# A change to a kernel

A Trainium2 kernel in Tile. Each change is traced through the code before it is run; then its result is given, and at the end why.

## The inputs

The reference program's inputs, by name, type and shape:

~~~text
L0_attn_x: float32 [2, 2048, 256]
L0_attn_Wq: float32 [256, 256]
L0_attn_bq: float32 [256]
L0_attn_Wk: float32 [256, 256]
L0_attn_bk: float32 [256]
L0_attn_Wv: float32 [256, 256]
L0_attn_bv: float32 [256]
L0_attn_Wo: float32 [256, 256]
L0_attn_bo: float32 [256]
L0_attn_rel_bias: float32 [32, 16]
L0_attn_W1: float32 [256, 256]
L0_attn_b1: float32 [256]
L0_attn_W2: float32 [256, 256]
L0_attn_b2: float32 [256]
L0_ffn_q_node_w: float32 [15, 256]
L0_ffn_q_node_b: float32 [15]
L0_ffn_q_w1: float32 [16, 256, 64]
L0_ffn_q_b1: float32 [16, 64]
L0_ffn_q_w2: float32 [16, 64, 256]
L0_ffn_q_b2: float32 [16, 256]
L0_ffn_k_node_w: float32 [15, 256]
L0_ffn_k_node_b: float32 [15]
L0_ffn_k_w1: float32 [16, 256, 64]
L0_ffn_k_b1: float32 [16, 64]
L0_ffn_k_w2: float32 [16, 64, 256]
L0_ffn_k_b2: float32 [16, 256]
L0_ffn_v_node_w: float32 [15, 256]
L0_ffn_v_node_b: float32 [15]
L0_ffn_v_w1: float32 [16, 256, 64]
L0_ffn_v_b1: float32 [16, 64]
L0_ffn_v_w2: float32 [16, 64, 256]
L0_ffn_v_b2: float32 [16, 256]
~~~

## The kernel

This version passes the check below. Parts that the changes do not touch are left out, as marked.

~~~python
from contextlib import ExitStack, nullcontext
import numpy as np
import concourse.bass as bass
from concourse import mybir
F32 = mybir.dt.float32
F32R = mybir.dt.float32r
BF = mybir.dt.bfloat16
U32 = mybir.dt.uint32
AF = mybir.ActivationFunctionType
ALU = mybir.AluOpType
AX = mybir.AxisListType
DRAM = bass.MemoryType.DRAM
PSUM = bass.MemoryType.PSUM
P = 128
S = 2048
D = 256
NB = 16
NF = 3
NL = 16
NN = 15
TS = 64
NT = 48
NOV = NT - NL
SL = NT * TS
NU = NT // 4
W1C = 132
WC = W1C + D
WB = 4
VA = 17
FK, FV, FQ = 0, 1, 2
LEAD = 3
NWARM = 16
VT = 14.3
SA = ((2.5, 5.5), (5.5, 9), (9, 13.5))
SC = ((6, 8.6), (8.6, 11.4), (11.4, 14.1))
ORDER = ((FK, FV, FQ), (FK, FQ, FV))
class Net:
    def __init__(self, tc, ctx, I, out):
        self.tc, self.nc, self.I, self.out = tc, tc.nc, I, out
        pool = lambda n, b, **k: ctx.enter_context(tc.tile_pool(name=n, bufs=b, **k))
        self.const = pool("const", 1)
        self.sb = pool("sb", 2)
        self.ps = pool("ps", 2, space=PSUM)
        self.dr = pool("dr", 1, space=DRAM)
        self.st = [dict() for _ in range(2)]
        self.gates, self.wdma = [], None
        dd = lambda n, s, dt=F32: self.dr.tile(s, dt, name=n)
# ... lines 48 to 54 left out
    def at(self, t):
        self.tc.cur_priority = int(t)
    def k4(self, name):
        return self.sb.tile([P, 1024], F32, name=name, tag="k4", bufs=22)
    def psT(self, name="psT", tag="A"):
        if tag == "M":
            return self.psM(name)[:, :512]
        return self.ps.tile([P, 512], F32, name=name, tag="A", bufs=4)
    def psM(self, name="psM"):
        return self.ps.tile([P, 1024], F32, name=name, tag="M", bufs=2)
    def prob(self):
        k = self.bign % 6 * 1024
        self.bign += 1
        return self.big[:, k : k + 1024]
    def row(self, name, shape=(P, D)):
        return self.sb.tile(list(shape), F32, name=name, tag="row", bufs=10)
    def setup(self):
        nc, I, c = self.nc, self.I, self.const
        def load(name, shape, src, eng=None):
            t = c.tile(shape, F32, name=name)
            (eng or nc.sync).dma_start(t, src)
            return t
        self.ident = load("ident", [P, P], I["ident"])
        self.nwT = load("nwT", [P, 2, NF * NN], I["node_wT"].rearrange("(c p) n -> p c n", p=P))
        nb = load("nb", [P, NF * NN], I["node_b"].broadcast_to((P, NF * NN)))
        self.nnb = c.tile([P, NF * NN], F32, name="nnb")
        nc.vector.tensor_scalar(self.nnb, nb, -1.0, None, ALU.mult)
        self.iot = load("iot", [P, 64], I["iot"])
        tri32 = load("tri32", [P, P], I["tri"])
        self.tri = c.tile([P, P], BF, name="trib")
        nc.vector.tensor_copy(self.tri, tri32)
        self.onesb = c.tile([P, P], BF, name="onesb")
        nc.vector.memset(self.onesb, 1.0)
        warm = self.row("warm").bitcast(BF)
        nc.vector.memset(warm, 0.0)
        ps = self.psT("warm")
        for k in range(NWARM):
            nc.tensor.matmul(ps, warm[:, :P], warm, start=True, stop=True)
        self.wbase = load("wbase", [P, NF * NOV], I["wbase"])
        self.ilts = load("ilts", [P, NF * NL], I["ilts"])
        self.mhalf = c.tile([P, 16], F32, name="mhalf")
        nc.vector.memset(self.mhalf, -0.5)
        self.hid = []
        for k in range(4):
            h = c.tile([P, P], F32, name=f"hid{k}")
            nc.vector.memset(h[64:P, :], 0.0)
            nc.vector.memset(h[64:65, :], 1.0)
            self.hid.append(h)
        self.hidn = 0
        self.wb = []
        for k in range(WB):
            w = c.tile([P, 2, WC], F32, name=f"wb{k}")
            nc.gpsimd.memset(w[64:P, :, W1C:], 0.0)
            self.wb.append(w)
        self.big = c.tile([P, NL * WC], F32, name="big")
        self.wr = self.big.rearrange("p (l d) -> p l d", l=NL)
        self.bign = 0
        for k in range(0, NL, 4):
            nc.gpsimd.memset(self.wr[64:P, k : k + 4, W1C:], 0.0)
        self.wn = 0
        self.XS = [self.dr.tile([SL, D], F32, name=f"xs{k}") for k in range(3)]
        self.YS = [[self.dr.tile([SL, D], F32, name=f"ys{b}{f}") for f in range(NF)] for b in range(2)]
        self.qka = [None] * 3
    def zero_slots(self, k):
        nc = self.nc
        if k == 0:
            self.zero = self.row("zero")
            nc.gpsimd.memset(self.zero, 0.0)
        x = self.XS[k].rearrange("(a p) d -> p a d", p=P)
        m = 8
        for a in range(0, SL // P, m):
            nc.sync.dma_start(x[:, a : a + m], self.zero[:, None, :].broadcast_to((P, m, D)))
    def late_setup(self):
        nc, I, c = self.nc, self.I, self.const
        def load(name, shape, src):
            t = c.tile(shape, F32, name=name)
            nc.sync.dma_start(t, src)
            return t
        ch = "(c p) n -> p c n"
        self.WqT = load("WqT", [P, 2, D], I["WqT"].rearrange(ch, p=P))
        self.WkT = load("WkT", [P, 2, D], I["WkT"].rearrange(ch, p=P))
        self.WvT = load("WvT", [P, 2, D], I["WvT"].rearrange(ch, p=P))
        self.WoT = load("WoT", [P, 2, D], I["WoT"].rearrange(ch, p=P))
        self.bqk = load("bqk", [P, 2, 2], I["bqk"].rearrange("w (c p) -> p w c", p=P))
        self.bv = load("bv", [P, D], I["bv"].broadcast_to((P, D)))
        self.bo = load("bo", [P, D], I["bo"].broadcast_to((P, D)))
        self.b12 = load("b2", [P, D], I["b2"].broadcast_to((P, D)))
        self.rb = load("rb", [P, 2, 16], I["rb2"].broadcast_to((P, 2, 16)))
        self.far = load("far", [P, 2, P], I["farm"])
        ones = c.tile([P, 16], F32, name="ones")
        nc.vector.memset(ones, 1.0)
        zeros = c.tile([P, 16], F32, name="zeros")
        nc.vector.memset(zeros, 0.0)
        self.zrow = self.dr.tile([1, S], F32, name="zrow")
        nc.sync.dma_start(self.zrow.rearrange("o (p a) -> (o p) a", p=P), zeros)
        self.one = self.dr.tile([1, S], F32, name="oned")
        nc.sync.dma_start(self.one.rearrange("o (p a) -> (o p) a", p=P), ones)
        self.w12 = self.sb.tile([P, 4, D], F32, name="w12", tag="h4", bufs=1)
        w1, w2 = self.w12[:, 0:2], self.w12[:, 2:4]
        self.b1 = b1 = self.sb.tile([P, 2], F32, name="b1", tag="b1", bufs=1)
# ... lines 155 to 158 left out
        self.W12 = c.tile([P, 2, D], F32, name="W12")
        for m in range(2):
            ps = self.psT("psw", "bg")
            for k in range(2):
                nc.tensor.matmul(ps[:, :D], w1[:, k, m * P : (m + 1) * P], w2[:, k, :], start=k == 0, stop=k == 1)
            nc.vector.tensor_copy(self.W12[:, m, :], ps[:, :D])
            yield
        ps = self.psT("psw", "bg")
        for k in range(2):
            nc.tensor.matmul(ps[:, :D], b1[:, k : k + 1].broadcast_to((P, P)), w2[:, k, :], start=k == 0, stop=k == 1)
        nc.vector.tensor_tensor(self.b12, ps[:, :D], self.b12, ALU.add)
        yield
    def behind(self):
        return self.tc.issue_after(self.wdma.ins) if self.wdma else nullcontext()
    def pool(self, m):
        if self.gates:
            self.gates[1] = m.ins
    def stats(self, x, mv):
        st = self.sb.tile([P, 6], F32, name="bnst", tag="bnst", bufs=3)
        self.nc.vector.bn_stats(st, x)
        self.nc.vector.bn_aggr(mv, st)
    def rstd(self, mv, n, eps):
        r = self.sb.tile([P, n], F32, name="rstd", tag=f"rstd{n}", bufs=5)
        v = self.sb.tile([P, n], F32, name="veps", tag=f"veps{n}", bufs=5)
        self.nc.vector.tensor_scalar(v, mv, eps, None, ALU.add)
        self.pool(self.nc.gpsimd.tensor_tensor(r, v, self.mhalf[:, :n], ALU.pow))
        return r
    def route_load(self, b, g, src):
        st = self.st[b]
        xt = self.k4("xn").rearrange("p (i d) -> p i d", i=4)
        st.setdefault("xn", [None] * 4)[g] = xt
        with self.behind():
            self.nc.sync.dma_start(xt, src[g * 512 : (g + 1) * 512].rearrange("(i p) d -> p i d", p=P))
    def layer_norm(self, x, mv, r, share):
        nc = self.nc
        for i in range(4):
            if i == 3 and share == "act":
                nm = self.sb.tile([P, 1], F32, name="nmean", tag="nmean", bufs=5)
                nc.vector.tensor_scalar(nm, mv[:, i, 0:1], -1.0, None, ALU.mult)
                nc.scalar.activation(x[:, i], x[:, i], AF.Identity, bias=nm)
                nc.scalar.activation(x[:, i], x[:, i], AF.Copy, scale=r[:, i : i + 1])
                continue
            (nc.gpsimd if i == 3 and share else nc.vector).tensor_scalar(
                x[:, i], x[:, i], mv[:, i, 0:1], r[:, i : i + 1], ALU.subtract, ALU.mult
            )
            if i < 2:
                yield
    def route_group(self, b, g, tag="bg", share=True):
        nc = self.nc
        st = self.st[b]
        if g == 0:
            st["bits"] = self.sb.tile([P, NB, NF * NN], BF, name="bits", tag="bits", bufs=1)
        xt = st["xn"][g]
        mv = self.sb.tile([P, 4, 2], F32, name="mv", tag="mv4", bufs=5)
# ... lines 213 to 217 left out
        yield
        yield from self.layer_norm(xt, mv, r, share)
        xT = self.k4("xT").rearrange("p (c t) -> p c t", c=2)
        for c in range(2):
            yield
            pt = self.psT("ptr", tag)
            for i in range(4):
                nc.tensor.transpose(pt[:, i * P : (i + 1) * P], xt[:, i, c * P : (c + 1) * P], self.ident)
            nc.scalar.copy(xT[:, c, :], pt)
        yield
        sc = self.psT("psc", "bg")
        for i in range(4):
            for c in range(2):
                nc.tensor.matmul(
                    sc[:, i * 64 : i * 64 + NF * NN], xT[:, c, i * P : (i + 1) * P], self.nwT[:, c, :],
                    start=c == 0, stop=c == 1,
                )
        nc.vector.tensor_tensor(
            st["bits"][:, 4 * g : 4 * g + 4, :],
            sc[:, :256].rearrange("p (i n) -> p i n", i=4)[:, :, : NF * NN],
            self.nnb[:, None, :].broadcast_to((P, 4, NF * NN)),
            ALU.is_ge,
        )
    def route_sort(self, b, f0=0, f1=NF):
        nc, v = self.nc, self.nc.vector
        st = self.st[b]
        n = f1 - f0
        G = NB * n
        bits = st["bits"].rearrange("p i (f n) -> p i f n", f=NF)[:, :, f0:f1]
        def shape(t, s):
            k = "abc"[: len(s) - 1]
            pat = "p (%s) -> p %s" % (" ".join(k), " ".join(k))
            return t[:, : int(np.prod(s[1:]))].rearrange(pat, **dict(zip(k, s[1:])))
        def T(name, s, dt=F32, bufs=1):
            m = int(np.prod(s[1:])) * NF // n
            return shape(self.sb.tile([P, m], dt, name=name, tag=name, bufs=bufs), s)
        def R(n, s):
            return shape(self.k4(n), s)
        cur = None
        for lev in range(4):
            w = 1 << lev
            nx = T(f"oh{lev}", [P, G, 2 * w], BF)
            n4 = nx.rearrange("p (i f) (w t) -> p i f w t", f=n, t=2)
            bl = bits[:, :, :, w - 1 : 2 * w - 1]
            if lev == 0:
                v.tensor_copy(n4[:, :, :, :, 1], bl)
                v.tensor_scalar(n4[:, :, :, :, 0], bl, -1.0, 1.0, ALU.mult, ALU.add)
            else:
                c4 = cur.rearrange("p (i f) w -> p i f w", f=n)
                v.tensor_tensor(n4[:, :, :, :, 1], c4, bl, ALU.mult)
                v.tensor_tensor(n4[:, :, :, :, 0], c4, n4[:, :, :, :, 1], ALU.subtract)
            cur = nx
            yield
        oh = cur.rearrange("p g l -> p (g l)")
        W = n * NL
        e01 = self.k4("ex").bitcast(BF)
        e01 = [e01[:, 1024 * k : 1024 * k + NB * W] for k in range(2)]
        ex = e01[0]
        v.memset(ex[:, :W], 0.0)
        v.tensor_copy(ex[:, W:], oh[:, : (NB - 1) * W])
        for k in range(4):
            s = W << k
            e2 = e01[(k + 1) % 2]
            v.tensor_copy(e2[:, :s], ex[:, :s])
            v.tensor_tensor(e2[:, s:], ex[:, s:], ex[:, : NB * W - s], ALU.add)
            ex = e2
            yield
        rk = R("rk", [P, NB, W])
        for lo in (0, NB * W // 2):
            ps = self.psT("psr", "bg")
            hi = lo + NB * W // 2
            nc.tensor.matmul(ps[:, : NB * W // 2], self.tri, oh[:, lo:hi], start=True, stop=False)
            nc.tensor.matmul(ps[:, : NB * W // 2], self.onesb, ex[:, lo:hi], start=False, stop=True)
            nc.scalar.copy(rk.rearrange("p i w -> p (i w)")[:, lo:hi], ps[:, : NB * W // 2])
            yield
        psn = self.psT("psn", "bg")
        nc.tensor.matmul(psn[:, :W], self.onesb, ex[:, (NB - 1) * W :], start=True, stop=False)
        nc.tensor.matmul(psn[:, :W], self.onesb, oh[:, (NB - 1) * W :], start=False, stop=True)
        yield
        cnt = T("cnt", [P, W])
        v.tensor_copy(cnt, psn[:, :W])
        yield
        il = self.iot[:, 16:32]
        v.tensor_scalar(cnt, cnt, -(TS + 1) / 2, 1 / TS, ALU.add, ALU.mult)
        v.tensor_scalar(cnt, cnt, 12582912.0, None, ALU.add)
        oc = T("oc", [P, n, NL])
        v.tensor_scalar(oc.rearrange("p f l -> p (f l)"), cnt, -12582912.0, 0.0, ALU.add, ALU.max)
        yield
        inc = T("inc0", [P, n, NL])
        v.tensor_copy(inc, oc)
        for k in range(4):
            s = 1 << k
            i2 = T(f"inc{(k + 1) % 2}", [P, n, NL])
            v.tensor_copy(i2[:, :, :s], inc[:, :, :s])
            v.tensor_tensor(i2[:, :, s:], inc[:, :, s:], inc[:, :, : NL - s], ALU.add)
            inc = i2
        yield
        gl = T("gl", [P, n, NL])
        v.tensor_tensor(gl, inc, oc, ALU.subtract)
        v.tensor_tensor(gl, gl, il[:, None, :].broadcast_to((P, n, NL)), ALU.subtract)
        v.tensor_scalar(gl, gl, NL - 1.0, float(TS), ALU.add, ALU.mult)
        glx = gl.rearrange("p f l -> p (f l)")[:, None, :].broadcast_to((P, NB, W))
        yield
        t1 = R("t1", [P, NB, W])
        v.scalar_tensor_tensor(t1, rk, float(TS), glx, ALU.is_ge, ALU.mult)
        yield
        v.tensor_tensor(rk, rk, self.ilts[:, None, :W].broadcast_to((P, NB, W)), ALU.add)
        yield
        v.tensor_tensor(t1, t1, rk, ALU.add)
        yield
        v.tensor_tensor(t1.rearrange("p i w -> p (i w)"), t1.rearrange("p i w -> p (i w)"), oh, ALU.mult)
        yield
        sl = T("sl", [P, G])
        v.tensor_reduce(sl, t1.rearrange("p i (f l) -> p (i f) l", f=n), AX.X, ALU.add)
        pos = T("pos", [P, NB, n], U32, 4)
        v.tensor_copy(pos.rearrange("p i f -> p (i f)"), sl)
        for f in range(f0, f1):
            st["pos", f] = pos[:, :, f - f0 : f - f0 + 1]
        for f in range(f0, f1):
            st["ph", f] = st.get(("ph", f), 0) + 1
        yield
        lf = T("lf", [P, n * NOV])
        for f in range(n):
            le = R("le", [P, NOV, NL])
            v.tensor_tensor(
                le, inc[:, f : f + 1, :].broadcast_to((P, NOV, NL)),
                self.iot[:, 16 : 16 + NOV].unsqueeze(2).broadcast_to((P, NOV, NL)), ALU.is_le,
            )
            yield
            v.tensor_reduce(lf[:, f * NOV : (f + 1) * NOV], le, AX.X, ALU.add)
            yield
        v.tensor_scalar(lf, lf, NL - 1.0, None, ALU.min)
        v.tensor_tensor(lf, lf, self.wbase[:, f0 * NOV : f1 * NOV], ALU.add)
        wix = T("wix", [P, n * NOV // 4], U32, 4)
        l4 = lf.rearrange("p (a e) -> p e a", e=4)
        l2 = T("lf2", [P, 2, n * NOV // 4])
        for e in range(2):
            v.scalar_tensor_tensor(l2[:, e], l4[:, 2 * e + 1], 64.0, l4[:, 2 * e], ALU.mult, ALU.add)
        v.scalar_tensor_tensor(wix, l2[:, 1], 4096.0, l2[:, 0], ALU.mult, ALU.add)
        for f in range(f0, f1):
            st["wix", f] = wix[:, (f - f0) * NOV // 4 : (f - f0 + 1) * NOV // 4]
    def xs(self, b, f):
        return self.XS[ORDER[b].index(f)]
    def scatter(self, b, f, i):
        tc, st = self.tc, self.st[b]
        ws = st.setdefault(("ws", f, st["ph", f]), [])
        with ExitStack() as after:
            for g in self.gates + [m.ins for m in ws[:1]]:
                after.enter_context(tc.issue_after(g))
            m = self.nc.gpsimd.indirect_dma_start(
                out=self.xs(b, f), out_offset=bass.IndirectOffsetOnAxis(ap=st["pos", f][:, i], axis=0),
                in_=st["xn"][i // 4][:, i % 4], in_offset=None,
            )
# ... lines 371 to 374 left out
    def leaves(self, f, k):
        wt, ls, l0 = self.I["wt"], slice(k, k + 4), f * NL + k
        self.nc.sync.dma_start(self.wr[:, ls, :W1C], wt[l0 : l0 + 4, :, :W1C].rearrange("t p d -> p t d"))
        self.wdma = self.nc.sync.dma_start(self.wr[0:65, ls, W1C:], wt[l0 : l0 + 4, :65, W1C:].rearrange("t p d -> p t d"))
    def mlp(self, b, f, u, tags=("bg", "bg", "bg"), here=False):
        nc, st = self.nc, self.st[b]
        rows = slice(4 * u * TS, 4 * (u + 1) * TS)
        xs = self.sb.tile([P, 2, D], F32, name="xs", tag="xs", bufs=3)
        ld = nc.sync.dma_start(xs, self.xs(b, f)[rows].rearrange("(j p) d -> p j d", p=P))
        for m in st["ws", f, st["ph", f]]:
            info = mybir.DependencyInfo(mybir.DependencyClass.Sync, mybir.DependencyReason.DATA)
            self.tc.add_manual_dep(ld.ins, m.ins.name, info, reason="rows of every scatter")
        wt, ws, wn = self.I["wt"], [], self.wn
        for j in range(2):
            t = 4 * u + 2 * j
            if here and t < NL:
                ws.append(self.wr[:, t : t + 2])
                continue
            w = self.wb[self.wn % WB]
            self.wn += 1
            ws.append(w)
            if t < NL:
                l0 = f * NL + t
                nc.sync.dma_start(w[:, :, :W1C], wt[l0 : l0 + 2, :, :W1C].rearrange("t p d -> p t d"))
                self.wdma = nc.sync.dma_start(w[0:65, :, W1C:], wt[l0 : l0 + 2, :65, W1C:].rearrange("t p d -> p t d"))
                continue
            if j == 0:
                c = u - NL // 4
            if here and j == 0:
                lw = nc.vector.value_load(st["wix", f][0:1, c : c + 1], min_val=0, max_val=64**4 - 1)
# ... lines 405 to 407 left out
            for k in range(2):
                e = 2 * j + k
                l = lw // 64**e if e else lw
                if here:
                    nc.vector.tensor_copy(w[:, k], self.big[:, bass.ds(l % NL * WC, WC)])
                    continue
                l = l % 64 if e < 3 else l
                self.wdma = nc.sync.dma_start(w[:, k], wt[bass.ds(l, 1)].rearrange("t p d -> p (t d)"))
        yield
        pt = self.psT("pxt", tags[0])
        for j in range(2):
            for c in range(2):
                m = 2 * j + c
                nc.tensor.transpose(pt[:, m * P : (m + 1) * P], xs[:, j, c * P : (c + 1) * P], self.ident)
        xT = self.sb.tile([P, 512], F32, name="mxT", tag="mxT", bufs=2)
        nc.scalar.copy(xT, pt)
        yield
        p1 = self.psT("p1", tags[1])
        for j in range(2):
            for c in range(2):
                for k in range(2):
                    m = (4 * j + 2 * c + k) * TS
                    nc.tensor.matmul(
                        p1[64 * k : 64 * k + 64, j * TS : (j + 1) * TS], ws[j][:, k, c * 64 : c * 64 + 64], xT[:, m : m + TS],
                        start=c == 0, stop=c == 1,
                    )
        hs = [self.hid[(self.hidn + k) % 4] for k in range(2)]
        self.hidn += 2
        for j in range(2):
            for k in range(2):
                q, js = slice(64 * k, 64 * k + 64), slice(j * TS, (j + 1) * TS)
                nc.scalar.activation(hs[k][0:64, js], p1[q, js], AF.Relu, bias=ws[j][q, k, P : P + 1])
        yield
        assert self.wn - wn <= WB, "weights overwritten before their use"
        p2 = self.psT("p2", tags[2])
        for j in range(2):
            for k in range(2):
                nc.tensor.matmul(
                    p2[64 * k : 64 * k + 64, j * D : (j + 1) * D], hs[k][:, j * TS : (j + 1) * TS], ws[j][:, k, W1C:],
                    start=True, stop=True,
                )
        y = self.sb.tile([P, 2, D], F32, name="y", tag="ys", bufs=2)
        nc.scalar.copy(y.rearrange("p j d -> p (j d)"), p2)
        nc.sync.dma_start(self.YS[b][f][rows].rearrange("(j p) d -> p j d", p=P), y)
    def ungather(self, b, f, i, t):
        with ExitStack() as after:
            for g in self.gates:
                after.enter_context(self.tc.issue_after(g))
            self.gathered = self.nc.gpsimd.indirect_dma_start(
                out=t, out_offset=None, in_=self.YS[b][f],
                in_offset=bass.IndirectOffsetOnAxis(ap=self.st[b]["pos", f][:, i], axis=0),
            )
    def ffn_kst(self, b, i):
        st = self.st[b]
        if i % 4 == 0:
            st["kst", i // 4] = self.k4("kst").rearrange("p (i d) -> p i d", i=4)
        self.ungather(b, FK, i, st["kst", i // 4][:, i % 4])
    def ffn_k(self, b, i0):
        nc, st = self.nc, self.st[b]
        j = i0 // 4
        if i0 % 4 == 0:
            for n in ("kh", "kl"):
                st[n, j] = self.k4(n).bitcast(F32R).rearrange("p (c k) -> p c k", c=2)
        pt = self.psT("pkt")
        p4 = pt.rearrange("p (c i t) -> p c i t", c=2, i=2)
        for k in range(2):
# ... lines 474 to 477 left out
        kh, kl = st["kh", j][:, :, ks], st["kl", j][:, :, ks]
        nc.scalar.copy(kh, p3)
        nc.vector.tensor_tensor(kl, p3, kh.bitcast(F32), ALU.subtract)
    def ffn_vst(self, b, i):
        st = self.st[b]
        if i % 4 == 0:
            st["vst", i // 4] = self.k4("vst").rearrange("p (i d) -> p i d", i=4)
        self.ungather(b, FV, i, st["vst", i // 4][:, i % 4])
    def ffn_v(self, b, i):
        nc, st = self.nc, self.st[b]
        j = i // 4
        if i % 4 == 0:
            for n in ("vh", "vl"):
                st[n, j] = self.k4(n).bitcast(F32R).rearrange("p (i d) -> p i d", i=4)
        if ("vst", j) in st:
            vr = st["vst", j][:, i % 4]
# ... lines 494 to 498 left out
        vh, vl = st["vh", j][:, i % 4], st["vl", j][:, i % 4]
        nc.scalar.copy(vh, vr)
        nc.vector.tensor_tensor(vl, vr, vh.bitcast(F32), ALU.subtract)
    def ffn_s(self, b, i):
        nc, st = self.nc, self.st[b]
        qr = self.row("qr")
        self.ungather(b, FQ, i, qr)
        yield
        pt = self.psT("pqt", "A")
        for c in range(2):
            nc.tensor.transpose(pt[:, c * P : (c + 1) * P], qr[:, c * P : (c + 1) * P], self.ident)
        qh = self.sb.tile([P, 2, P], F32R, name="qh", tag="qh", bufs=2)
        ql = self.sb.tile([P, 2, P], F32R, name="ql", tag="ql", bufs=2)
        p3 = pt[:, :256].rearrange("p (c k) -> p c k", c=2)
        nc.scalar.copy(qh, p3)
        nc.vector.tensor_tensor(ql, p3, qh.bitcast(F32), ALU.subtract)
        terms = [(qh, c, r) for c in range(2) for r in ("kh", "kl")] + [(ql, c, "kh") for c in range(2)]
        m2 = self.sb.tile([P, 2], F32, name="m2", tag="m2", bufs=2)
        sh = []
        for h in range(2):
            yield
            ps = self.psM("s")
            for n, (q, c, r) in enumerate(terms):
                if n == 3:
                    yield
                for k in range(2):
# ... lines 525 to 527 left out
                    )
            nc.vector.tensor_reduce(m2[:, h : h + 1], ps, AX.X, ALU.max)
            sh.append(ps)
        nm = self.sb.tile([P, 1], F32, name="nm", tag="nm", bufs=2)
        nc.vector.tensor_reduce(nm, m2, AX.X, ALU.max)
        nc.vector.tensor_scalar(nm, nm, -1.0 / 16, None, ALU.mult)
        yield
        z2 = self.sb.tile([P, 2], F32, name="z2", tag="z2", bufs=3)
# ... lines 536 to 542 left out
    def ffn_o(self, b, i, src, dst):
        nc, st = self.nc, self.st[b]
# ... lines 545 to 548 left out
        def tr(g):
            tp = self.psT("ppt", "A")
            for k in range(4):
                kb = 4 * g + k
                nc.tensor.transpose(tp[:, k * P : (k + 1) * P], pr[kb // 8][:, kb % 8 * P : (kb % 8 + 1) * P], self.ident)
            ph = self.sb.tile([P, 512], F32R, name="ph", tag="ph", bufs=3)
            pl = self.sb.tile([P, 512], F32R, name="pl", tag="pl", bufs=3)
            nc.scalar.copy(ph, tp)
            nc.vector.tensor_tensor(pl, tp, ph.bitcast(F32), ALU.subtract)
            return ph, pl
        def mm(g, ph, pl):
            for k in range(4):
                kb = 4 * g + k
                for n, (p, r) in enumerate(((ph, "vh"), (ph, "vl"), (pl, "vh"))):
                    nc.tensor.matmul(
                        acc[:, :D], p[:, k * P : (k + 1) * P], st[r, g][:, k, :],
                        start=kb == 0 and n == 0, stop=kb == 15 and n == 2,
                    )
# ... lines 567 to 569 left out
        yield
        acc = self.psT("oacc", "A")
        mm(0, *a[0])
        yield
# ... lines 574 to 580 left out
        z = self.sb.tile([P, 1], F32, name="z", tag="z", bufs=2)
        nc.vector.tensor_reduce(z, z2, AX.X, ALU.add)
        nc.vector.tensor_scalar(z, z, 2.0, None, ALU.mult)
        nc.vector.reciprocal(z, z)
        o = self.row("o")
        nc.vector.scalar_tensor_tensor(o, acc[:, :D], z, xr, ALU.mult, ALU.add)
        nc.sync.dma_start(dst[i * P : (i + 1) * P], o)
    def mid_prep(self, b, g):
        nc = self.nc
        h = self.sb.tile([P, 4, D], F32, name="h", tag="h4", bufs=1)
        nc.sync.dma_start(h, self.X1[b][g * 512 : (g + 1) * 512].rearrange("(i p) d -> p i d", p=P))
        yield
        mv = self.sb.tile([P, 4, 2], F32, name="mv", tag="mv4", bufs=5)
# ... lines 594 to 598 left out
        yield
        yield from self.layer_norm(h, mv, r, False)
        hT = self.k4("hT").rearrange("p (c t) -> p c t", c=2)
        for c in range(2):
            yield
            pt = self.psT("pht", "bg")
            for i in range(4):
                nc.tensor.transpose(pt[:, i * P : (i + 1) * P], h[:, i, c * P : (c + 1) * P], self.ident)
            nc.scalar.copy(hT[:, c, :], pt)
        yield
        for i in range(4):
            nc.gpsimd.tensor_tensor(h[:, i], h[:, i], self.bo, ALU.add)
        nc.sync.dma_start(self.H[b][g * 512 : (g + 1) * 512].rearrange("(i p) d -> p i d", p=P), h)
        for w, (wt, dst) in enumerate(((self.WqT, self.QD), (self.WkT, self.KD))):
            for m in range(2):
                ps = self.psT("pqk", "bg")
                for c in range(2):
                    nc.tensor.matmul(ps, wt[:, c, m * P : (m + 1) * P], hT[:, c, :], start=c == 0, stop=c == 1)
                hi = self.sb.tile([P, 512], F32R, name="qhi", tag="xs", bufs=3)
                lo = self.sb.tile([P, 512], F32R, name="qlo", tag="ys", bufs=2)
                bias = self.bqk[:, w, m : m + 1]
                nc.scalar.activation(hi, ps, AF.Identity, bias=bias)
                nc.vector.scalar_tensor_tensor(lo, ps, bias, hi.bitcast(F32), ALU.add, ALU.subtract)
                rows = slice(m * P, (m + 1) * P)
                nc.sync.dma_start(dst[b][0, rows, g * 512 : (g + 1) * 512], hi.bitcast(F32))
                nc.sync.dma_start(dst[b][1, rows, g * 512 : (g + 1) * 512], lo.bitcast(F32))
                yield
        for i in range(4):
            ps = self.psT("pv", "bg")
            for c in range(2):
                nc.tensor.matmul(ps[:, :D], hT[:, c, i * P : (i + 1) * P], self.WvT[:, c, :], start=c == 0, stop=c == 1)
            va = self.sb.tile([P, NB, VA], F32, name="va", tag="va", bufs=2)
# ... lines 631 to 638 left out
    def head_load(self, b, h, parts=2):
        nc, st = self.nc, self.st[b]
        v = self.sb.tile([P, NB * VA + 16], F32, name="vv", tag="vv", bufs=3)
# ... lines 642 to 644 left out
        sl = (b * NB + h) % 3
# ... lines 646 to 666 left out
        st["mx", h] = self.sb.tile([P, NB, 4], F32, name="mx", tag="mx", bufs=3)[:, :, :parts]
    def head_max(self, b, h, u):
        nc, st = self.nc, self.st[b]
# ... lines 670 to 673 left out
        ps = self.psM("pmx") if w == 2 else self.psT("pmx")
# ... lines 675 to 681 left out
    def head_shift(self, b, h):
        nc, st = self.nc, self.st[b]
        qka = st["q", h]
        m = self.sb.tile([P, NB], F32, name="m16", tag="m16", bufs=2)
# ... lines 686 to 689 left out
        mr = self.sb.tile([NB, P], F32R, name="mr", tag="mr", bufs=2)
        nc.scalar.activation(mr, pm[:NB, :P], AF.Copy, scale=-1.0)
        for e in range(2):
            nc.sync.dma_start(
                qka[e][48:49].bitcast(F32).rearrange("o (c t) -> o c t", c=8), mr[8 * e : 8 * e + 8].bitcast(F32)
            )
    def head_exp(self, b, h, kb, wide=False):
        nc, st = self.nc, self.st[b]
        qka = st["q", h]
# ... lines 699 to 714 left out
    def head_pv(self, b, h, kb):
        nc, st = self.nc, self.st[b]
        if kb == 0:
            st["pacc", h] = self.psT("pacc", "A")
        acc = st["pacc", h]
        pt = st.pop(("pt", h, kb))
        for j in range(4):
            nc.tensor.matmul(
                acc[32 * j : 32 * j + 32, :], st["vv", h][:, kb * VA : kb * VA + 32],
                pt[j // 2][:, j % 2 * 512 : j % 2 * 512 + 512],
                start=kb == 0, stop=kb == NB - 1, tile_position=(0, 32 * j),
            )
    def head_bias(self, b, h):
        nc, st = self.nc, self.st[b]
        tb = self.sb.tile([P, 3, P], F32, name="tb", tag="tb", bufs=2)
# ... lines 730 to 737 left out
        ps = self.psT("pnb", "bg")
# ... lines 739 to 747 left out
        sv = self.sb.tile([P, 2, 16], F32, name="sv", tag="sv", bufs=2)
# ... lines 749 to 756 left out
        fs = self.sb.tile([P, 16], F32, name="fs", tag="fs", bufs=2)
        nc.vector.tensor_copy(fs, pf[:, :16])
        st["fs", h] = fs
    def head_out(self, b, h):
        nc, st, v = self.nc, self.st[b], self.nc.vector
        row = self.row
        tok = slice(h * P, (h + 1) * P)
        ac = self.sb.tile([P, 512], F32, name="ac", tag="mxT", bufs=2)
# ... lines 765 to 780 left out
        rz = self.sb.tile([P, 4, 4, 1], F32, name="rz", tag="rz", bufs=2)
# ... lines 782 to 788 left out
        for x, y, wt, nm in ((a, hb, self.WoT, "pwo"), (hb, nb, self.W12, "pw12")):
# ... lines 790 to 802 left out
            mv = self.sb.tile([P, 2], F32, name="mv1", tag="mv1", bufs=2)
            self.stats(a, mv)
            r = self.sb.tile([P, 1], F32, name="r1", tag="r1", bufs=2)
# ... lines 806 to 810 left out
class Plan:
    def __init__(self):
        self.steps, self.n = [], 0
    def add(self, t, f):
        self.steps.append((t, len(self.steps), f))
        self.n = -1
    def spread(self, fs, t0, t1):
        for k, f in enumerate(fs):
            self.add(t0 + (t1 - t0) * k / len(fs), f)
    def gen(self, g, ts):
        for t in ts:
            self.add(t, lambda: next(g, None))
    def run(self, pos):
        if self.n < 0:
            self.steps.sort(key=lambda p: p[:2])
            self.n = 0
        while self.n < len(self.steps) and self.steps[self.n][0] <= pos:
            self.steps[self.n][2]()
            self.n += 1
    def flush(self):
        self.run(float("inf"))
def line(t0, t1, n):
    return [t0 + (t1 - t0) * k / n for k in range(n)]
def build(tc, I, out):
    with ExitStack() as ctx:
# ... lines 836 to 839 left out
        def scatters(b, f):
            return [lambda i=i: n.scatter(b, f, i) for i in range(NB)]
        def route(p, b, g, t, d=1):
            p.gen(n.route_group(b, g, share=p is not pc), [t + d * x for x in (0, 0.07, 0.14, 0.21, 0.4, 0.47, 0.54, 0.75, 0.82, 0.95)])
        def prep(p, b, g, t, d=1):
            ts = (0, 0.3, 0.36, 0.42, 0.48, 0.66, 0.73, 0.8, 1.08, 1.16, 1.25, 1.33, 1.41, 1.49, 1.56, 1.63, 1.7, 1.8)
            p.gen(n.mid_prep(b, g), [t + d * x for x in ts])
        def sort(p, b, t0, t1, f0=0, f1=NF):
            p.gen(n.route_sort(b, f0, f1), [t0 + (t1 - t0) * (k + 2 * (k > 7) + (k > 10)) / 27 for k in range(24 + 2 * (f1 - f0))])
        def mlps(p, b, spans):
            ends = []
            for f, (t0, t1) in zip(ORDER[b], spans):
                d = (t1 - t0) / NU
                for u in range(NU):
                    t = t0 + u * d
                    ld = max([t - 1.95 * d] + [e + 1e-4 for e in ends[-2:-1]])
                    p.gen(n.mlp(b, f, u), [ld, max(ld, t - 1.4 * d), max(ld, t - 0.7 * d), t])
                    ends.append(t)
        def stage(blocks, plan, hooks):
            N = len(blocks)
            o = [n.ffn_o(b, i, src, dst) for b, i, src, dst in blocks]
            s = [n.ffn_s(b, i) for b, i, _, _ in blocks]
            pos = [0.0]
            def go(k, part, g, cost):
                next(g, None)
                pos[0] += cost
                for f in hooks.get((k, part), ()):
                    f()
                plan.run(pos[0])
            none = iter(())
            S = lambda k: s[k] if k < N else none
# ... lines 871 to 884 left out
            def loop():
                for k in range(N):
                    pos[0] = float(k)
                    go(k, "S0a", S(k + 2), 0.105)
                    go(k, "tr1", o[k], 0.035)
# ... lines 890 to 905 left out
        def values(b, j):
            return [lambda i=i: n.ffn_v(b, i) for i in range(4 * j, 4 * j + 4)]
        def keys(b):
            return [lambda i=i: n.ffn_k(b, i) for i in range(0, NB, 2)]
        def change(p):
            k = keys(1)
            p.spread([lambda i=i: n.ffn_kst(1, i) for i in range(NB)], 9.5, 13)
            p.spread([lambda i=i: n.ffn_vst(1, i) for i in range(8)], VT, VT + 0.7)
            p.spread([lambda i=i: n.ffn_vst(1, i) for i in range(8, NB)], max(14.6, VT + 0.7), VT + 1.4)
            for j, t in enumerate((15.7, 15.85, 16.1, 16.3)):
                p.spread(values(1, j), t, t + 0.1)
            return {(13, "mm3"): k[0:4], (14, "S0a"): k[4:6], (14, "tr1"): k[6:8]}
        plan = Plan()
        put = plan.add
        def sroute(b, t0, t1, t2):
            for g in range(4):
                gg = n.route_group(b, g, "A", "act")
                put(t0 + (t1 - t0) * g / 4, lambda gg=gg: list(gg))
            if b:
                put(t2, lambda: list(n.route_sort(b)))
                return
            k, qv = n.route_sort(b, 0, 1), n.route_sort(b, 1, NF)
            for j, g in enumerate((k, qv)):
                put(t2 + j, lambda g=g: [next(g, None) for _ in range(23)])
                put(t2 + 2, lambda g=g: list(g))
        def xload(b, src, gs=range(4)):
            for g in gs:
                n.route_load(b, g, src)
# ... lines 934 to 943 left out
        for j, f in enumerate(ORDER[0]):
            plan.spread([lambda f=f, k=k: n.leaves(f, k) for k in range(0, NL, 4)], 52 + 45 * j if j else 5.5, 52 + 45 * j + 0.5 if j else 6)
            dt = 45 / NU
            for u in range(NU):
                g = n.mlp(0, f, u, ("M", "A", "A"), True)
                t = 52 + 45 * j + u * dt
                plan.gen(g, [max(52 + 45 * j, t - 0.9 * dt)] + [t + k * dt / 3 for k in range(3)])
        put(1.5, lambda: xload(1, xin[1]))
        sroute(1, 14, 20, 104)
# ... lines 953 to 959 left out
        with manual():
# ... lines 961 to 970 left out
            NH = len(seq)
# ... lines 972 to 1006 left out
                def do_max():
                    if s + 1 < NH:
                        f = next(maxs[s + 1], None) or (s + 2 < NH and next(maxs[s + 2], None))
                        if f:
                            f()
# ... lines 1012 to 1046 left out
            sort(pc, 1, 2.8, 4, 0, 1)
            sort(pc, 1, 4, 6, 1, NF)
            for f, t in zip(ORDER[1], (4, 6, 7.8)):
                pc.spread(scatters(1, f), t, t + 1.2)
# ... lines 1051 to 1053 left out
_BT = (8, 12, 16, 23, 32, 46, 64, 91)
def _bucket(n):
    m = abs(n)
    r = m if m < 8 else 7 + sum(m >= t for t in _BT)
    return min(r, 15) + (16 if n < 0 else 0)
def host(inputs):
    a = {k: np.ascontiguousarray(v) for k, v in inputs.items()}
    A = lambda n: a["L0_attn_" + n]
    Fn = lambda p, n: a[f"L0_ffn_{p}_{n}"]
    f32 = np.float32
    order = ("k", "v", "q")
    I = {}
    I["x"] = A("x").reshape(2 * S, D)
    I["node_wT"] = np.concatenate([Fn(p, "node_w") for p in order], 0).T
    I["node_b"] = np.concatenate([Fn(p, "node_b") for p in order], 0)[None]
    wt = np.zeros((64 // NL, NL, P, WC), f32)
    for f, p in enumerate(order):
        w1, b1, w2, b2 = (Fn(p, n) for n in ("w1", "b1", "w2", "b2"))
        wt[f, :, :, 0:64] = w1[:, :P]
        wt[f, :, :, 64:128] = w1[:, P:]
        wt[f, :, :64, 128] = b1
        wt[f, :, 64:, 128] = b1
        wt[f, :, :64, W1C:] = w2
        wt[f, :, 64, W1C:] = b2
    I["wt"] = wt.reshape(64, P, WC)
    for n in ("Wq", "Wk", "Wv", "Wo"):
        I[n + "T"] = A(n).T
    I["W1"] = A("W1")
    I["W2T"] = A("W2").T
    I["bqk"] = np.stack([A("bq"), A("bk")])
    for n in ("bv", "bo", "b1", "b2"):
        I[n] = A(n)[None]
    rb = A("rel_bias")
    I["rb2"] = np.stack([rb[31], rb[15]])[None]
    kp, dl, qp = np.meshgrid(np.arange(P), np.arange(-1, 2), np.arange(P), indexing="ij")
    bk = np.vectorize(_bucket)(kp + 128 * dl - qp)
    I["toep"] = np.moveaxis(rb[bk], -1, 0)
    tt = np.arange(P) // 8
    dt = tt[None, :] - tt[:, None]
    I["farm"] = np.stack([dt >= 2, dt <= -2], 1).astype(f32)
    I["ident"] = np.eye(P, dtype=f32)
    I["tri"] = np.triu(np.ones((P, P), f32), 1)
    io = np.zeros((P, 64), f32)
    io[:, 16 : 16 + NOV] = np.arange(NOV)
    I["iot"] = io
    I["wbase"] = np.tile(NL * np.repeat(np.arange(NF), NOV), (P, 1)).astype(f32)
    I["ilts"] = np.tile(float(TS) * np.arange(NL), (P, NF)).astype(f32)
    return {k: np.ascontiguousarray(v) for k, v in I.items()}
def kernel(**inputs):
    import concourse.bacc as _bacc
    import concourse.tile as _tile
    from concourse.bass_utils import run_bass_kernel_spmd as _run
    nc = _bacc.Bacc("TRN2", target_bir_lowering=False, num_devices=1)
    arrays = host(inputs)
    I = {n: nc.dram_tensor(n, v.shape, mybir.dt.from_np(v.dtype), kind="ExternalInput").ap() for n, v in arrays.items()}
    out = nc.dram_tensor("out", (2 * S, D), F32, kind="ExternalOutput").ap()
    with _tile.TileContext(nc, schedule_with_timeline_sim=True) as tc:
        build(tc, I, out)
    r = _run(nc, [arrays], core_ids=[0])
    return np.asarray(r.results[0]["out"]).reshape(2, S, D)
~~~

## The check

Each version is built for the chip and then run in the instruction-level simulator with its race detector on. The run must end, and the outputs must be finite and agree with the reference within bounds. A version can fail by a data race, a semaphore race, a deadlock, NaN or inf, wrong values, a read of memory that it has not written, or a refusal by the build. The simulator fills memory that was never written with NaN and refuses most reads of bytes that still belong to an earlier tile. Tile gives a tile its slot at its first write; tiles of one tag take their slots in the order in which the code first writes them, while other ready work may be reordered; a deadlock over slots is found when the kernel is built. The race detector takes semaphore waits and drains, with what follows from them, as order. Queue order serves between TensorE's matmuls and transposes, except in the row-tile case below; on another engine it does not order a compute instruction's write after an earlier compute instruction's read, whatever the distance. It also counts as data races, when nothing orders them, two engines on one PSUM bank and 32-partition quadrant, reads included; two matmuls from different row tiles of one tiling mode into one bank and quadrant; and two Pool instructions in which different Q7 cores both read or both write the same 16 partitions, the cores being counted from each operand's start partition. A wait on an engine's compute instruction covers its earlier compute instructions. Most reads of SBUF or PSUM bytes last written under another tensor's name are refused, padding included.

## Change 1, to the kernel above

~~~diff
--- before.py
+++ after.py
@@ -92,6 +92,11 @@
             nc.tensor.matmul(ps, warm[:, :P], warm, start=True, stop=True)
         self.wbase = load("wbase", [P, NF * NOV], I["wbase"])
         self.ilts = load("ilts", [P, NF * NL], I["ilts"])
+        self.ilg = load("ilg", [P, NL], I["ilg"])
+        self.lmask = load("lmask", [P, NF * (NL + 1)], I["lmask"])
+        self.smask = c.tile([P, NL * NB], BF, name="smask")
+        nc.gpsimd.memset(self.smask, 1.0)
+        nc.gpsimd.memset(self.smask.rearrange("p (w i) -> p w i", i=NB)[:, :, 0:1], 0.0)
         self.mhalf = c.tile([P, 16], F32, name="mhalf")
         nc.vector.memset(self.mhalf, -0.5)
         self.hid = []
@@ -242,7 +247,6 @@
         nc, v = self.nc, self.nc.vector
         st = self.st[b]
         n = f1 - f0
-        G = NB * n
         bits = st["bits"].rearrange("p i (f n) -> p i f n", f=NF)[:, :, f0:f1]
         def shape(t, s):
             k = "abc"[: len(s) - 1]
@@ -256,83 +260,73 @@
         cur = None
         for lev in range(4):
             w = 1 << lev
-            nx = T(f"oh{lev}", [P, G, 2 * w], BF)
-            n4 = nx.rearrange("p (i f) (w t) -> p i f w t", f=n, t=2)
-            bl = bits[:, :, :, w - 1 : 2 * w - 1]
+            nx = T(f"oh{lev}", [P, n, 2 * w * NB], BF)
+            n4 = nx.rearrange("p f (w t i) -> p f w t i", w=w, t=2)
+            bl = bits[:, :, :, w - 1 : 2 * w - 1].rearrange("p i f w -> p f w i")
             if lev == 0:
-                v.tensor_copy(n4[:, :, :, :, 1], bl)
-                v.tensor_scalar(n4[:, :, :, :, 0], bl, -1.0, 1.0, ALU.mult, ALU.add)
+                v.tensor_copy(n4[:, :, :, 1], bl)
+                v.tensor_scalar(n4[:, :, :, 0], bl, -1.0, 1.0, ALU.mult, ALU.add)
             else:
-                c4 = cur.rearrange("p (i f) w -> p i f w", f=n)
-                v.tensor_tensor(n4[:, :, :, :, 1], c4, bl, ALU.mult)
-                v.tensor_tensor(n4[:, :, :, :, 0], c4, n4[:, :, :, :, 1], ALU.subtract)
+                c4 = cur.rearrange("p f (w i) -> p f w i", w=w)
+                v.tensor_tensor(n4[:, :, :, 1], c4, bl, ALU.mult)
+                v.tensor_tensor(n4[:, :, :, 0], c4, n4[:, :, :, 1], ALU.subtract)
             cur = nx
             yield
-        oh = cur.rearrange("p g l -> p (g l)")
         W = n * NL
-        e01 = self.k4("ex").bitcast(BF)
-        e01 = [e01[:, 1024 * k : 1024 * k + NB * W] for k in range(2)]
-        ex = e01[0]
-        v.memset(ex[:, :W], 0.0)
-        v.tensor_copy(ex[:, W:], oh[:, : (NB - 1) * W])
-        for k in range(4):
-            s = W << k
-            e2 = e01[(k + 1) % 2]
-            v.tensor_copy(e2[:, :s], ex[:, :s])
-            v.tensor_tensor(e2[:, s:], ex[:, s:], ex[:, : NB * W - s], ALU.add)
-            ex = e2
-            yield
-        rk = R("rk", [P, NB, W])
-        for lo in (0, NB * W // 2):
+        N = W * NB
+        oh = cur.rearrange("p f l -> p (f l)")
+        ex = self.k4("ex").bitcast(BF)[:, :N]
+        M = NL * NB
+        v.memset(ex.rearrange("p (f m) -> p f m", f=n)[:, :, 0:1], 0.0)
+        for lo in range(0, N, M):
+            hi = lo + M - 1
+            v.tensor_tensor_scan(ex[:, lo + 1 : hi + 1], oh[:, lo:hi], self.smask[:, 1:], 0.0, ALU.add, ALU.mult)
+            yield
+        last = lambda t: t.rearrange("p (w i) -> p w i", i=NB)[:, :, NB - 1]
+        psn = self.psT("psn", "bg")
+        nc.tensor.matmul(psn[:, :W], self.onesb, last(ex), start=True, stop=False)
+        nc.tensor.matmul(psn[:, :W], self.onesb, last(oh), start=False, stop=True)
+        yield
+        rk = R("rk", [P, W, NB])
+        rkf = rk.rearrange("p w i -> p (w i)")
+        for lo in range(0, N, 512):
             ps = self.psT("psr", "bg")
-            hi = lo + NB * W // 2
-            nc.tensor.matmul(ps[:, : NB * W // 2], self.tri, oh[:, lo:hi], start=True, stop=False)
-            nc.tensor.matmul(ps[:, : NB * W // 2], self.onesb, ex[:, lo:hi], start=False, stop=True)
-            nc.scalar.copy(rk.rearrange("p i w -> p (i w)")[:, lo:hi], ps[:, : NB * W // 2])
-            yield
-        psn = self.psT("psn", "bg")
-        nc.tensor.matmul(psn[:, :W], self.onesb, ex[:, (NB - 1) * W :], start=True, stop=False)
-        nc.tensor.matmul(psn[:, :W], self.onesb, oh[:, (NB - 1) * W :], start=False, stop=True)
-        yield
+            m = min(512, N - lo)
+            nc.tensor.matmul(ps[:, :m], self.tri, oh[:, lo : lo + m], start=True, stop=False)
+            nc.tensor.matmul(ps[:, :m], self.onesb, ex[:, lo : lo + m], start=False, stop=True)
+            nc.scalar.copy(rkf[:, lo : lo + m], ps[:, :m])
+            yield
         cnt = T("cnt", [P, W])
-        v.tensor_copy(cnt, psn[:, :W])
-        yield
-        il = self.iot[:, 16:32]
-        v.tensor_scalar(cnt, cnt, -(TS + 1) / 2, 1 / TS, ALU.add, ALU.mult)
-        v.tensor_scalar(cnt, cnt, 12582912.0, None, ALU.add)
-        oc = T("oc", [P, n, NL])
-        v.tensor_scalar(oc.rearrange("p f l -> p (f l)"), cnt, -12582912.0, 0.0, ALU.add, ALU.max)
-        yield
-        inc = T("inc0", [P, n, NL])
-        v.tensor_copy(inc, oc)
-        for k in range(4):
-            s = 1 << k
-            i2 = T(f"inc{(k + 1) % 2}", [P, n, NL])
-            v.tensor_copy(i2[:, :, :s], inc[:, :, :s])
-            v.tensor_tensor(i2[:, :, s:], inc[:, :, s:], inc[:, :, : NL - s], ALU.add)
-            inc = i2
-        yield
+        v.tensor_scalar(cnt, psn[:, :W], 1.0, -(TS + 1) / 2, ALU.max, ALU.add)
+        v.tensor_scalar(cnt, cnt, 1 / TS, 12582912.0, ALU.mult, ALU.add)
+        oc = T("oc", [P, n, NL + 1])
+        v.memset(oc[:, :, 0:1], 0.0)
+        v.tensor_scalar(oc[:, :, 1:], cnt.rearrange("p (f l) -> p f l", f=n), -12582912.0, None, ALU.add)
+        yield
+        sm = T("sm", [P, n, NL + 1])
+        fl = lambda t: t.rearrange("p f l -> p (f l)")
+        v.tensor_tensor_scan(fl(sm), fl(oc), self.lmask[:, : n * (NL + 1)], 0.0, ALU.add, ALU.mult)
         gl = T("gl", [P, n, NL])
-        v.tensor_tensor(gl, inc, oc, ALU.subtract)
-        v.tensor_tensor(gl, gl, il[:, None, :].broadcast_to((P, n, NL)), ALU.subtract)
-        v.tensor_scalar(gl, gl, NL - 1.0, float(TS), ALU.add, ALU.mult)
-        glx = gl.rearrange("p f l -> p (f l)")[:, None, :].broadcast_to((P, NB, W))
-        yield
-        t1 = R("t1", [P, NB, W])
-        v.scalar_tensor_tensor(t1, rk, float(TS), glx, ALU.is_ge, ALU.mult)
-        yield
-        v.tensor_tensor(rk, rk, self.ilts[:, None, :W].broadcast_to((P, NB, W)), ALU.add)
-        yield
-        v.tensor_tensor(t1, t1, rk, ALU.add)
-        yield
-        v.tensor_tensor(t1.rearrange("p i w -> p (i w)"), t1.rearrange("p i w -> p (i w)"), oh, ALU.mult)
-        yield
-        sl = T("sl", [P, G])
-        v.tensor_reduce(sl, t1.rearrange("p i (f l) -> p (i f) l", f=n), AX.X, ALU.add)
-        pos = T("pos", [P, NB, n], U32, 4)
-        v.tensor_copy(pos.rearrange("p i f -> p (i f)"), sl)
+        ilg = self.ilg[:, None, :].broadcast_to((P, n, NL))
+        v.scalar_tensor_tensor(gl, sm[:, :, :NL], float(TS), ilg, ALU.mult, ALU.add)
+        yield
+        rl = R("rl", [P, W, NB])
+        v.tensor_tensor(rl, rk, self.ilts[:, :W].unsqueeze(2).broadcast_to((P, W, NB)), ALU.add)
+        yield
+        v.tensor_tensor(rl.rearrange("p w i -> p (w i)"), rl.rearrange("p w i -> p (w i)"), oh, ALU.mult)
+        yield
+        v.scalar_tensor_tensor(rkf, rkf, float(TS), oh, ALU.is_ge, ALU.mult)
+        yield
+        v.tensor_tensor(rk, rk, fl(gl).unsqueeze(2).broadcast_to((P, W, NB)), ALU.mult)
+        yield
+        v.tensor_tensor(rk, rk, rl, ALU.add)
+        yield
+        sl = T("sl", [P, n, NB])
+        v.tensor_reduce(sl, rk.rearrange("p (f l) i -> p f i l", f=n), AX.X, ALU.add)
+        pos = T("pos", [P, n, NB], U32, 4)
+        v.tensor_copy(fl(pos), fl(sl))
         for f in range(f0, f1):
-            st["pos", f] = pos[:, :, f - f0 : f - f0 + 1]
+            st["pos", f] = pos[:, f - f0].unsqueeze(2)
         for f in range(f0, f1):
             st["ph", f] = st.get(("ph", f), 0) + 1
         yield
@@ -340,7 +334,7 @@
         for f in range(n):
             le = R("le", [P, NOV, NL])
             v.tensor_tensor(
-                le, inc[:, f : f + 1, :].broadcast_to((P, NOV, NL)),
+                le, sm[:, f : f + 1, 1:].broadcast_to((P, NOV, NL)),
                 self.iot[:, 16 : 16 + NOV].unsqueeze(2).broadcast_to((P, NOV, NL)), ALU.is_le,
             )
             yield
@@ -1097,6 +1091,8 @@
     io[:, 16 : 16 + NOV] = np.arange(NOV)
     I["iot"] = io
     I["wbase"] = np.tile(NL * np.repeat(np.arange(NF), NOV), (P, 1)).astype(f32)
+    I["ilg"] = np.tile(float(TS) * (NL - 1 - np.arange(NL)), (P, 1)).astype(f32)
+    I["lmask"] = np.tile((np.arange(NF * (NL + 1)) % (NL + 1) > 0).astype(f32), (P, 1))
     I["ilts"] = np.tile(float(TS) * np.arange(NL), (P, NF)).astype(f32)
     return {k: np.ascontiguousarray(v) for k, v in I.items()}
 def kernel(**inputs):
~~~

### Trace

1. The hunks in order.
- setup: loads `ilg` [P,16] and `lmask` [P,51]; adds `smask` [P,256] bf16, written by two GpSimd memsets.
- route_sort: `G` removed.
- One-hot tiles `oh{lev}` change from (i f)(w t) order to f (w t i) order.
- `ex` is built by a memset and `tensor_tensor_scan`; `psn` is moved ahead of the `psr` loop, and the read of `psn` now follows that loop; PSUM tag "A", bufs=4.
- `cnt`, `oc` [P,n,17], `sm` by a scan, `gl`, new k4 tile `rl`, `sl`, `pos` [P,n,NB].
- `le` reads `sm[:, f, 1:]`.
- host: `ilg`, `lmask`.

2. `smask`. The second memset overwrites column 0 of every group of 16 after the first. Both are on GpSimd, both start at partition 0, so each Q7 core keeps its own 16 partitions. The write-after-write is on one tile under dependency tracking. All 256 columns are written before the scan reads `smask[:, 1:]`.

3. One-hot. At lev 0, w=1: `nx` is [P,n,32], n4 [P,n,1,2,16], `n4[:, :, :, 1]` is [P,n,1,16], and `bl` is p f w i. At lev 3, w=8: 256 columns per f; c4 views the previous 128 columns as (w=8, i=16), whose w is the previous (w t). Leaf index is 2w+t as before. Tile size is m = n·2w·16·3//n, which is 768 at lev 3, the same as before. Each operand has three free dims.

4. Who writes all of `ex`? For n=3, N=768, M=256. The memset writes columns 0, 256, 512. Scans: lo=0 writes 1..255 from `oh[0:255]`; lo=256 writes 257..511; lo=512 writes 513..767. Every column is covered; 768 fits the 2048 bf16 columns of a k4 tile. With the recurrence state = (oh[j] + state)·smask[j+1], ex[j+1] is the exclusive sum over i within a leaf, reset where j+1 is a multiple of 16. Values are at most 15, exact in bf16.

5. Is a bf16 output of an add scan accepted? The line is `v.tensor_tensor_scan(ex[...], oh[...], self.smask[:, 1:], 0.0, ALU.add, ALU.mult)` with `ex` bf16. The check names low-precision accumulation as a builder refusal. The Trainium skill does not say whether a scan falls under it. Both SBUF inputs start at partition 0, and bf16 offsets lo+1 are element-aligned. The operand order of the recurrence is also not stated in the Trainium skill; with the other common form, (data0 op0 state) op1 data1 is what step 4 used. This stays an open risk.

6. `psn`. `last(ex)` is a bf16 moving operand with step 16 and W columns (16, 32, 48). Count per leaf = column sums of ex[15] + oh[15], the total over tokens. Accumulation start/stop flags are paired in one bank.

7. Does holding `psn` longer exhaust tag "A"? `psT` ignores "bg" and uses tag "A", bufs=4. Old: `psn` written, one yield, then `tensor_copy(cnt, psn)`. New: `psn` written, yield, `psr` lo=0, yield, (for N=768) `psr` lo=512, yield, then `cnt` reads `psn`. So `psn` is live across two or three yields, while one `psr` at a time is needed: two "A" slots for the sort. In `sroute` for b=1, `list(n.route_sort(b))` runs without interleaving. For b=0 the first 23 `next` calls run in one step. In `sort(pc, 1, ...)` the steps interleave with `ffn_o`, which holds `oacc` across yields and rotates `ppt`, plus `pqt` and the "bg" tiles of mlps, each read within its own step. Long-lived: `oacc` (one, perhaps two at a handover) and `psn`; short-lived tiles free themselves. With a free pool, three held and one rotating still progress. Whether `manual()` fixes the order is left out, as are the loop's lines.

8. Yield counts against the time list. New count: 4 levels, n scans, 1 after `psn`, ceil(N/512) ranks, 1 after `oc`, 1 after `gl`, 5 elementwise, 1 after `pos`, 2n for `le`: 13 + 3n + r. For n=1: 17; n=2: 20; n=3: 24. `sort` gives 24+2n `next` calls, 26, 28, 30, enough to finish each generator. The old count was 21+2n. With 23 calls in `sroute`, n=1 finishes entirely at t2 and n=2 now finishes at t2+1, so its `wix` is set earlier; tag bufs 4. `pos` is set earlier than before relative to the scatters, never later. The `sort` time gaps after k=7 and k=10 now fall at other steps: for n=1, `psn` is written at k=5 and read at k=7; for n=2 written at k=6, read at k=8, across the gap of two extra units, about 0.2 of a block.

9. Overflow count. cnt=0: max gives 1, (1−32.5)/64 = −0.49 rounds to 0. cnt=64: 0.492 rounds to 0. cnt=65: 0.508 rounds to 1. cnt=128: 1.49 gives 1. The mult and add are now fused in one instruction in fp32; the product by 1/64 is exact, so the rounding is the same. No negative remains, so the dropped max is not missed.

10. `sm`. `oc[:, :, 0]` is zeroed and 1..16 written; all n·17 columns are written. `lmask` is 0 at multiples of 17, so state resets to 0 there; sm[l] for l in 0..15 is the exclusive sum, sm[1:] the inclusive sum. Output is fp32. Old gl = (excl − l + 15)·64; new gl = excl·64 + 64·(15−l). Equal. `le` gets the inclusive sums as before.

11. Slots. rl = (rk + 64·l)·oh is computed before `rk` is overwritten; then rk = (rk ≥ 64)·oh·gl + rl. This equals the old (ge·gl + rk + ilts)·oh. The rank loop for n=3 covers 0..511 and 512..767; n=1 has m=256. The reduce over l on p f i l gives [P,n,16]. `pos[:, f-f0].unsqueeze(2)` is [P,16,1], so `st["pos", f][:, i]` is [P,1] as before. Besides `le`, k4 use is `ex`, `rk`, `rl`, the same three as `ex`, `rk`, `t1`.

12. Space. New constants add 64 + 204 + 512 bytes per partition; `inc0`, `inc1` go and `sm` comes. The total cannot be formed from the printed lines.

13. Weighing. Arithmetic, coverage and ordering close in steps 2 to 11. Two risks remain: a builder refusal of the bf16 add scan in step 5, met first if it exists, and a PSUM slot deadlock from the longer life of `psn`, possible only under the unseen manual order. The riskiest new read, `ex` by the matmuls, is closed by `v.memset(ex.rearrange(...)[:, :, 0:1], 0.0)` with the scans. A pass is forecast, with the refusal as the main alternative.

Verdict before the run: it passes the check (chance of passing: 57 in 100).

### Result

The version passed the check.

## Why change 1 passed

A near version deadlocked:

~~~text
DeadlockException: Deadlock detected!
Tile rl_28076 (needed by I-28077, InstTensorTensor from kernel.py::317) is waiting for a slot of tag 'k4' of pool 'sb' (bufs=22); all of that tag's slots are held by ex_28018, kh_27006, kh_27056, kh_27101, kh_27151, kl_27007, kl_27057, kl_27102, kl_27152, rk_28031, vh_27401, vh_27425, vh_27452, vh_27465, vl_27402, vl_27426, vl_27453, vl_27466, xn_23734, xn_24777, xn_25972, xn_27724.
If the tiles on a line above must be live at the same time, raise bufs= for their tag or give some of them another tag.
  line 1109, in kernel: with _tile.TileContext(nc, schedule_with_timeline_sim=True) as tc:
~~~

From that version to this one:

~~~diff
--- before.py
+++ after.py
@@ -276,6 +276,5 @@
         N = W * NB
         oh = cur.rearrange("p f l -> p (f l)")
-        k4 = self.k4("ex").bitcast(BF)
-        ex, m1 = k4[:, :N], k4[:, 1024 : 1024 + N]
+        ex = self.k4("ex").bitcast(BF)[:, :N]
         M = NL * NB
         v.memset(ex.rearrange("p (f m) -> p f m", f=n)[:, :, 0:1], 0.0)
@@ -312,6 +311,4 @@
         v.scalar_tensor_tensor(gl, sm[:, :, :NL], float(TS), ilg, ALU.mult, ALU.add)
         yield
-        v.scalar_tensor_tensor(m1, rkf, float(TS), oh, ALU.is_ge, ALU.mult)
-        yield
         rl = R("rl", [P, W, NB])
         v.tensor_tensor(rl, rk, self.ilts[:, :W].unsqueeze(2).broadcast_to((P, W, NB)), ALU.add)
@@ -319,7 +316,7 @@
         v.tensor_tensor(rl.rearrange("p w i -> p (w i)"), rl.rearrange("p w i -> p (w i)"), oh, ALU.mult)
         yield
-        v.tensor_tensor(
-            rk, m1.rearrange("p (w i) -> p w i", i=NB), fl(gl).unsqueeze(2).broadcast_to((P, W, NB)), ALU.mult
-        )
+        v.scalar_tensor_tensor(rkf, rkf, float(TS), oh, ALU.is_ge, ALU.mult)
+        yield
+        v.tensor_tensor(rk, rk, fl(gl).unsqueeze(2).broadcast_to((P, W, NB)), ALU.mult)
         yield
         v.tensor_tensor(rk, rk, rl, ALU.add)
~~~

The tightest place is tag "k4", `bufs=22`, not PSUM. A tile keeps its slot until its last access, and `rl` asks for a slot at its first write, `v.tensor_tensor(rl, rk, self.ilts...)`.

The near version's message lists the 22 holders: four each of `kh`, `kl`, `vh`, `vl` and `xn` (20), plus `ex_28018` and `rk_28031`. `rl_28076` would be the 23rd. There `ex, m1 = k4[:, :N], k4[:, 1024 : 1024 + N]` put the mask `m1` inside the `ex` tile. `m1` was last read by the `v.tensor_tensor(rk, m1..., fl(gl)...)` after the writes of `rl`, and `rl` itself reads `rk`. Neither slot could be released before `rl` took one. The other 20 likely wait on work downstream of the sort; the `xn` tiles are read by scatters that need `pos`.

Here `ex = self.k4("ex").bitcast(BF)[:, :N]` is last read by the matmul `self.onesb, ex[:, lo : lo + m]` in the `psr` loop, which needs no new k4 slot. The mask is formed in place by `v.scalar_tensor_tensor(rkf, rkf, float(TS), oh, ALU.is_ge, ALU.mult)` after `rl` has read `rk`. So `rl` can take the slot that `ex` releases: 20 + 2 = 22. The rule comes from the message and the code. The near version gave no program.

The trace in hindsight. No single step decided it: steps 4 and 9 to 11 closed coverage and arithmetic, but step 11 counted k4 names without their lifetimes, and step 13 ranked PSUM tag "A" as the slot risk. The real margin was k4: 20 slots held elsewhere, two left.

Step 8 is false in "The old count was 21+2n": the old `route_sort` has 20+2n yields (4 levels, 4 doubling steps, 2 rank blocks, one each after `psn`, `cnt`, `oc`, `inc` and `gl`, 4 elementwise, 1 after `pos`, 2n for `le`); 21+2n is the number of `next` calls that finish it. Its counts for the new code hold. Step 5 is false in saying that the check names low-precision accumulation as a refusal: the check speaks only of a refusal by the build.

Steps 5, 7 and 12 rested on unstated behaviour or left-out lines. The result settles that the build accepts the bf16 scan, that "A" does not deadlock, and that the space fits; on a chip, not run.

To carry over. When a change reorders or packs scratch tiles of a shared tag, find the last access of each tile and count how many are live at each new tile's first write against `bufs`. A second view packed into a tile extends the life of the whole slot if it is accessed after the first view's last access.
